# A change to a kernel

A Trainium2 kernel in Tile. Each change is traced through the code before it is run; then its result is given, and at the end why.

## The inputs

The reference program's inputs, by name, type and shape:

~~~text
L0_attn_x: float32 [2, 1024, 512]
L0_attn_ln_gamma: float32 [512]
L0_attn_ln_beta: float32 [512]
L0_attn_W_in: float32 [512, 8]
L0_attn_b_in: float32 [8]
L0_attn_decay_logit: float32 [8]
L0_attn_W_out: float32 [8, 512]
L0_attn_b_out: float32 [512]
L0_attn_D_skip: float32 [512]
L0_attn_W_down: float32 [512, 8]
L0_attn_b_down: float32 [8]
L0_attn_W_up: float32 [8, 512]
L0_attn_b_up: float32 [512]
L0_ffn_W1: float32 [2048, 512]
L0_ffn_W2: float32 [512, 2048]
L0_ffn_W3: float32 [2048, 512]
L1_attn_W_qkv: float32 [1536, 512]
L1_attn_b_qkv: float32 [1536]
L1_attn_W_out: float32 [512, 512]
L1_attn_b_out: float32 [512]
L1_ffn_w_gate: float32 [512, 2048]
L1_ffn_w_up: float32 [512, 2048]
L1_ffn_w_down: float32 [2048, 512]
~~~

## The kernel

This version passes the check below. Parts that the changes do not touch are left out, as marked.

~~~python
import math
from contextlib import ExitStack
import concourse.bass as bass
import concourse.tile as tile
from concourse import mybir
from concourse.masks import make_identity
from concourse._compat import with_exitstack
F32 = mybir.dt.float32
BF16 = mybir.dt.bfloat16
AF = mybir.ActivationFunctionType
ALU = mybir.AluOpType
PSUM = bass.MemoryType.PSUM
P = 128
B, S, D = 2, 1024, 512
N = B * S
TT = 512
NTT = N // TT
NJ = TT // P
KC = D // P
HID = 2048
G = 4
GW = HID // G
NC = HID // P
R = 8
NH, HD = 16, 32
HG = NH * HD // P
QT = S // P
# ... lines 28 to 30 left out
def two_layers(ctx: ExitStack, tc: tile.TileContext, t: dict, out: bass.AP):
    nc = tc.nc
    cst = ctx.enter_context(tc.tile_pool(name="cst", bufs=1))
    res = ctx.enter_context(tc.tile_pool(name="res", bufs=1))
    sm = ctx.enter_context(tc.tile_pool(name="sm", bufs=3))
    ps = ctx.enter_context(tc.tile_pool(name="ps", bufs=1, space=PSUM))
    def mark():
        return len(nc.cur_bb.bb.instructions)
    def in_program_order(start):
        engines = [e.engine for e in (nc.tensor, nc.vector, nc.scalar, nc.gpsimd)]
        last = {}
        for ins in nc.cur_bb.bb.instructions[start:]:
            if ins.engine in engines:
                if ins.engine in last:
                    tc.add_manual_dep(
# ... lines 46 to 49 left out
                        reason="program order",
# ... lines 51 to 54 left out
        return ps.tile([P, 2, 512], F32, tag=f"wide{which}", name=name)
    def ps_wide(name):
        nonlocal wides
        wides += 1
        return ps_pair(name, wides % 3)
    def ps_bank(name, which):
        return ps.tile([P, 512], F32, tag=f"bank{which}", name=name)
    def ps_tr(name):
        return ps_wide(name)[:, 0, :].rearrange("p (k c) -> p k c", c=P)
    x1 = {}
    def load_x(i):
        x1[i] = res.tile([P, NJ, D], F32, tag=f"x1_{i}", name=f"x1_{i}")
        for j in range(NJ):
            r = i * TT + j * P
            nc.sync.dma_start(out=x1[i][:, j, :], in_=t["x"][r : r + P, :])
    start0 = mark()
    load_x(0)
    ident = cst.tile([P, P], F32, name="ident")
    make_identity(nc, ident)
    bqk = cst.tile([P, 2 * HG], F32, name="bqk")
    bo = cst.tile([P, D], F32, name="bo_bc")
    mhalf = cst.tile([P, 4], F32, name="mhalf")
    nc.gpsimd.memset(mhalf, -0.5)
    def rstd(dst, var, name):
        n = var.shape[1]
        ve = sm.tile([P, 4], F32, tag="ve", name=f"ve_{name}")
        nc.vector.tensor_scalar_add(ve[:, :n], var, EPS)
        nc.gpsimd.tensor_tensor(dst, ve[:, :n], mhalf[:, :n], ALU.pow)
    def statistics(mv, rs, src, n, name):
        st = sm.tile([P, 4, 6], F32, tag="st", name=f"st_{name}")
        for j in range(n):
            nc.vector.bn_stats(st[:, j, :], src[:, j, :])
            nc.vector.bn_aggr(mv[:, j, :], st[:, j, :])
        rstd(rs, mv[:, :, 1], name)
    def offsets(nm, mv, rs):
        nc.vector.scalar_tensor_tensor(nm, mv[:, :, 0], -1.0, rs, ALU.mult, ALU.mult)
    def scaled(dst, src, nm, rs, j):
        nc.scalar.activation(
            dst, src, AF.Identity, scale=rs[:, j : j + 1], bias=nm[:, j : j + 1]
        )
    def transpose_rows(dst, src, j, banks, act):
        pts = [bank.rearrange("p (k c) -> p k c", c=P) for bank in banks]
        for m, pt in enumerate(pts):
            for k in range(KC):
                nc.tensor.transpose(pt[:, k, :], src[m][:, k * P : (k + 1) * P], ident)
        for m, pt in enumerate(pts):
            d = dst[:, :, (j + m) * P : (j + m + 1) * P]
            if act:
# ... lines 103 to 112 stand in the diff
            nc.vector.tensor_sub(tt[1], y[:, 2:, :], tt[0])
        def second():
            nc.vector.tensor_sub(tt[2], y[:, 2:, :], y[:, :2, :])
            nc.vector.tensor_sub(tt[3], x[:, 2:, :], tt[1])
        return tt, first, second
    def combine_w(pool, w1, w2, name):
        s = [
            pool.tile([P, 2, 2, P], F32, tag=f"s{m}", name=f"s{m}_{name}") for m in range(1, 5)
        ]
        nc.gpsimd.tensor_add(s[0], w2[:, :, :2, :], w2[:, :, 2:, :])
        nc.gpsimd.tensor_sub(s[1], s[0], w1[:, :, :2, :])
        nc.gpsimd.tensor_sub(s[2], w1[:, :, :2, :], w2[:, :, :2, :])
        nc.gpsimd.tensor_sub(s[3], w1[:, :, 2:, :], s[1])
        return s
    def products(pair, a, x, start=False, stop=False, of=(0, 1)):
        for m in of:
            for k in range(2):
                nc.tensor.matmul(
                    pair[:, m, :], a[:, m, k, :], x[:, k, :],
                    start=start and k == 0, stop=stop and k == 1, skip_group_check=True,
                )
    turns = 0
    def gate_up(pool, name, w1, w2, s, x, y, tt, h, hook, first=None, split=False):
        nonlocal turns
        e = [pool.tile([P, 2, TT], F32, tag=f"e{m}", name=f"e{m}_{name}") for m in range(1, 4)]
        pa, pc = (ps_pair(f"p{m}_{name}", (turns + m) % 3) for m in (0, 2))
        turns += 1
        def silu(m, i, gate):
            nc.scalar.activation(h(m, i), gate, AF.Silu)
        def up(m, i, lin):
            nc.vector.tensor_mul(h(m, i), h(m, i), lin)
        pb = None
        def other_half(of=(0, 1)):
            nonlocal pb
            if 0 in of:
                pb = ps_pair(f"p1_{name}", turns % 3)
            products(pb, w1[:, :, 2:, :], x[:, 2:, :], start=True, stop=True, of=of)
            if 1 in of:
                nc.vector.tensor_add(e[0], e[0], pb)
                hook(3)
# ... lines 153 to 155 left out
        if first:
            other_half()
            y, tt = first()
        products(pc, s[0], tt[0], start=True)
        hook(1)
        products(pa, s[1], tt[1])
        nc.scalar.copy(e[1], pa)
        hook(2)
        if not first:
            other_half((0,) if split else (0, 1))
        products(pa, s[2], tt[2])
# ... lines 167 to 174 left out
        products(pa, w2[:, :, 2:, :], tt[3], stop=True)
# ... lines 176 to 184 left out
    def down_by_seven(pool, hs, td, quarters_w, first_block, in_place=False):
        sd, banks, e1, u2 = {}, {}, {}, {}
        def quarters_h(n, half):
            h = hs[n].rearrange("p (q two) b n -> p q two b n", two=2)
            js = slice(half * TT // 2, (half + 1) * TT // 2)
            return [h[:, :, c, i, js] for i in range(2) for c in range(2)]
        def half_tile(tag, name):
            return pool.tile([P, 2, TT // 2], F32, tag=tag, name=name)
        def hidden_first(n, half, tags=("sd2", "sd3", "sd4")):
# ... lines 194 to 207 left out
        def product(n, half, m, bank=None, tags=("de1", "de2")):
            h11, h12, s1, h22 = quarters_h(n, half)
            w11, t3, w21, w22 = quarters_w(n)
            s2, s3, s4 = sd.get((n, half), (None,) * 3)
            t1, t2, t4, t3 = (td[n] + [t3])[:4]
            lhs, rhs = (
                (h11, w11), (s2, t2), (h12, w21), (s1, t1), (s3, t3), (s4, w22), (h22, t4)
            )[m]
            if m in (0, 1, 3, 4):
                if bank is None:
                    bank = ps_bank(f"d{m}_{n}_{half}", (m + half) % 2)
                banks[half, m % 2] = bank
            out_ = banks[half, m % 2].rearrange("p (j d) -> p j d", j=2)
            for j in range(2):
                for q in range(2):
                    nc.tensor.matmul(
                        out_[:, j, :], lhs[:, q, j * P : (j + 1) * P], rhs[:, q],
                        start=m in (0, 1, 3, 4) and j == q == 0, stop=j == q == 1,
                        skip_group_check=True,
# ... lines 227 to 240 left out
        def products_of(n, half):
            for m in range(7):
                yield product, n, half, m
                if m == 1:
                    yield add_u2, n, half, (0, 1), (1, 0)
                if m == 4:
                    yield add_u2, n, half, (1, 1)
        return hidden_first, hidden_last, product, products_of
    xt0, xt1 = {}, {}
    wqk = {}
    def load_qk(hg):
        wqk[hg] = res.tile([P, KC, 2, P], F32, tag="wqk", name=f"wqk_{hg}", bufs=2)
        for m in range(2):
            nc.sync.dma_start(
                out=wqk[hg][:, :, m, :],
                in_=t["WqkvT"][:, m * D + hg * P : m * D + (hg + 1) * P].rearrange(
# ... lines 257 to 259 left out
    with tc.tile_pool(name="a", bufs=1) as a:
        NU = NC // 2
        w13 = {}
        def load_w13(m):
            pool, tag = (a, "w13") if m // 2 % 2 else (res, "wqk")
            w13[m] = pool.tile([P, 2, KC, P], F32, tag=tag, name=f"w13_{m}", bufs=2)
# ... lines 266 to 287 left out
        def row(name):
            return a.tile([P, D], F32, tag="row", name=name, bufs=2)
# ... lines 290 to 296 left out
        nc.sync.dma_start(out=bqk, in_=t["bqk"])
        nc.sync.dma_start(out=bo, in_=t["bo"].partition_broadcast(P))
        now, turn = (0, 0), 0
        def two_banks(name):
            if now < (3, 0):
                return [ps_bank(f"{name}_{n}", n) for n in range(2)]
            pair = ps_pair(name, turns % 3)
            return [pair[:, n, :] for n in range(2)]
        def one_bank(name):
            nonlocal turn
            if now < (3, 0):
                turn += 1
                return ps_bank(name, turn % 2)
# ... lines 310 to 312 left out
        while step < P:
            nxt = a.tile([P, TT], F32, tag="rank", name=f"had{step}", bufs=2)[:, :P]
# ... lines 315 to 321 left out
        def fwht_rows(q, half):
# ... lines 323 to 325 left out
            for c in range(NC // 2 * half, NC // 2 * (half + 1), 4):
                bank = one_bank(f"pw_{q}_{c}")
                nc.tensor.matmul(bank, had, w2h[:, q, c : c + 4, :], start=True, stop=True)
                nc.scalar.activation(
                    w2x[q][0][:, c : c + 4, :].rearrange("p c d -> p (c d)"), bank,
# ... lines 331 to 397 left out
        def stats_tiles(name, *shape):
            return [sm.tile([P, NJ, *shape], F32, name=f"{name}_{i}", bufs=1) for i in range(NTT)]
# ... lines 400 to 412 left out
        def ln_scale(i, half, tag="z", dve=False):
# ... lines 414 to 429 left out
        def ln_turn(i, half):
            if half == 0:
                xt0[i] = res.tile([P, KC, TT], F32, tag=f"xt_{i}", name=f"xt0_{i}")
# ... lines 433 to 435 left out
        def ln_spread(i):
            s2[i] = sm.tile([P, NJ], F32, tag="s2", name=f"s2_{i}", bufs=4)
# ... lines 438 to 440 left out
        def to_rank(i, n):
# ... lines 442 to 444 left out
            sb = a.tile([P, TT], F32, tag="rank", name=f"rank{n}_{i}", bufs=2)
# ... lines 446 to 471 left out
        def scan(i):
            ht[i] = a.tile([P, TT], F32, tag="ht", name=f"ht_{i}", bufs=2)
            first = (i * TT) % S == 0
            nc.vector.tensor_tensor_scan(
                ht[i], decay.to_broadcast([P, TT]), us.pop(i),
                0.0 if first else ht[i - 1][:, TT - 1 : TT], ALU.mult, ALU.add,
            )
        def load_again(i, half):
            for j in (2 * half, 2 * half + 1):
                r = i * TT + j * P
# ... lines 482 to 490 left out
        def branch_out(i, half):
            banks = two_banks(f"pe_{i}_{half}")
            js = (2 * half, 2 * half + 1)
            for bank, j in zip(banks, js):
                rows = slice(32 * j, 32 * j + R + 2)
                nc.tensor.matmul(
                    bank, ht[i][rows, j * P : (j + 1) * P], wo_aug[rows, :], start=True, stop=True
                )
            for m, (bank, j) in enumerate(zip(banks, js)):
                y = ys[i, half][:, m, :]
                nc.vector.scalar_tensor_tensor(
                    y, y, s2[i][:, j : j + 1], bank, ALU.mult, ALU.add
# ... lines 503 to 539 left out
        mv1 = [sm.tile([P, NJ, 2], F32, name=f"mv1_{i}", bufs=1) for i in range(2)]
        rs1 = [sm.tile([P, NJ], F32, name=f"rs1_{i}", bufs=1) for i in range(2)]
# ... lines 542 to 553 left out
        def next_turn(i, half):
            if half == 0:
                xt1[i] = res.tile([P, KC, TT], F32, tag=f"xt_{i}", name=f"xt1_{i}")
            z = zs.pop((i, half))
            rows = [z[:, m, :] for m in range(2)]
            transpose_rows(xt1[i], rows, 2 * half, two_banks(f"pt_d{i}_{half}"), True)
        def mlp_out(i, half):
            banks = two_banks(f"acc_{i}_{half}")
            js = (2 * half, 2 * half + 1)
            for bank, j in zip(banks, js):
                rows = slice(32 * j, 32 * j + R + 1)
                nc.tensor.matmul(
                    bank, hf_t[i][rows, j * P : (j + 1) * P], wup_aug[rows, :],
                    start=True, stop=True,
                )
            for bank, j in zip(banks, js):
                r = x1[i][:, j, :]
                nc.vector.tensor_add(r, r, bank)
# ... lines 572 to 577 left out
        def down_weights(n, m):
            w11, w12, w21, w22 = quarters_w(n)
# ... lines 580 to 583 left out
            t1, t2, t4 = (v.rearrange("p q (s d) -> p q s d", s=2) for v in td[n])
            if m == 0:
                if n < NU // 2:
                    nc.gpsimd.tensor_sub(w12, w22, w12)
                nc.gpsimd.tensor_add(t2, w12, w11)
            elif m == 1:
                nc.gpsimd.tensor_sub(t1, w22, t2)
            else:
                nc.gpsimd.tensor_sub(t4, w21, t2)
# ... lines 593 to 596 left out
        def put0(n, at, *what):
            between.setdefault((n + at // 7, at % 7), []).append(what)
        for n in range(NU - 1):
# ... lines 600 to 605 left out
            for half, at in enumerate(places):
                put0(u, at[0] - half, hidden_first, n, half)
                for f, *args in products_of(n, half):
                    if f == down:
                        place = at[args[2]]
                    put0(u, place + (f != down), f, *args)
                    if f == down and args[2] == 0:
                        put0(u, place, hidden_last, n, half)
            for m, (k, f) in enumerate(((1, 1), (3, 1), (6, 1))):
                at = places[1][k] + f
                put0(u, at, down_weights, n + 1, m)
# ... lines 617 to 619 left out
        for half in range(2):
# ... lines 621 to 624 left out
        for q, places in enumerate(((2, 4), (5, 6), (10, 11), (12, 13))):
            for half, at in enumerate(places):
                put0(0, at, fwht_rows, q, half)
# ... lines 628 to 632 left out
        for i, steps in enumerate((
# ... lines 634 to 650 left out
        for i, steps in enumerate((
# ... lines 652 to 654 left out
        )):
            for k, n in enumerate(steps):
# ... lines 657 to 660 left out
        for half in range(2):
# ... lines 662 to 664 left out
        def keep_awake(n, what):
            bank = ps_pair(f"awake_{n}", 2)[:, 0, :P]
            for _ in range(n):
                nc.tensor.matmul(bank, ident, what, start=True, stop=True)
# ... lines 669 to 682 left out
        tt, next_tt, second = None, None, None
        def begin():
            nonlocal tt
            tt, make_first, second = combine_x(a, xt0[0], xt0[1], "a0")
            make_first()
            put0(0, 2, second)
            weights_of[0][2].extend(combine_w(a, *w_first, "a0"))
            return xt0[1], tt
# ... lines 691 to 694 left out
        ln_scale(1, 1, "t4")
# ... lines 696 to 700 left out
        for n in range(2 * NU):
            i0 = 2 * (n // NU)
            if n % 2 == 0:
                h = h0[n // 2] = a.tile([P, 4, 2, TT], F32, tag="h0", name=f"h0_{n}", bufs=2)
            if n == NU:
                tt = next_tt
                second()
            def hook(at):
                nonlocal now, second, next_tt
                now = n, at
                for f, *args in between.pop((n, at), ()):
                    f(*args)
                if at == 5 and n + 1 < 2 * NU:
                    weights_of[n + 1] = unit_weights(n + 1)
                if (n, at) == (NU - 1, 5):
                    next_tt, first, second = combine_x(a, xt0[2], xt0[3], "a1")
                    first()
            gate_up(
                a, f"a{n}", *weights_of[n], xt0[i0], xt0.get(i0 + 1), tt,
# ... lines 720 to 727 left out
        for f, *args in between.pop((2 * NU, 0), ()):
            f(*args)
        n, second_half = NU - 1, list(products_of(NU - 1, 1))
        for step in products_of(n, 0):
            for f, *args in (step, second_half.pop(0)):
                if f == down and args[2] == 0:
                    hidden_first(n, args[1], *([("", "e1", "t1")] if args[1] else []))
                if f == down and args[1] and args[2] in (0, 1, 3, 4):
                    f(*args, ps_wide(f"d{args[2]}_{n}")[:, 0, :], ("e2", "e3"))
                else:
                    f(*args)
                if f == down and args[2] == 0:
                    hidden_last(n, args[1])
    in_program_order(start0)
    first_gu = {}
    sums = ctx.enter_context(tc.tile_pool(name="sums", bufs=1))
    with tc.tile_pool(name="b", bufs=1, reuse_waits="tile") as b:
        qk = {
            (0, m): b.tile([P, S], F32, tag=f"qk{m}", name=f"qk{m}_0", bufs=3) for m in range(2)
        }
        vals = {(0, 0, 0): b.tile([P, D], F32, tag="v", name="v_0_0_0", bufs=12)}
        wv = b.tile([P, KC, D], F32, tag="wvo", name="wv")
# ... lines 750 to 764 left out
            out=allowed, in_=allowed, compare_op=ALU.is_ge, fill=0.0,
            base=0, pattern=[[1, P]], channel_multiplier=-1,
        )
        identb = b.tile([P, P], BF16, name="identb")
        nc.vector.tensor_copy(identb, ident)
        onesb = b.tile([P, P], BF16, name="onesb")
        nc.gpsimd.memset(onesb, 1.0)
        ones = b.tile([P, HD], F32, name="ones")
        nc.gpsimd.memset(ones, 1.0)
        parts3 = [b.tile([P, QT, 4, HD], BF16, name=f"parts_{i}") for i in range(2)]
        for z in parts3:
            nc.gpsimd.memset(z, 0.0)
        last_z = {}
        mv_l = [sm.tile([P, NJ, 2], F32, name=f"mv_l_{i}", bufs=1) for i in range(2)]
        rs_l, nm_l = (
            [sm.tile([P, NJ], F32, name=f"{n}_l_{i}", bufs=1) for i in range(2)]
            for n in ("rs", "nm")
        )
        def last_stats(i, j):
            st = sm.tile([P, 4, 6], F32, tag="st", name=f"st_l_{i}_{j}")
            nc.vector.bn_stats(st[:, 0, :], x1[i][:, j, :])
            nc.vector.bn_aggr(mv_l[i - 2][:, j, :], st[:, 0, :])
            if j % 2:
                js = slice(j - 1, j + 1)
                rstd(rs_l[i - 2][:, js], mv_l[i - 2][:, js, 1], f"l{i}_{j}")
        def last_norm(i, half):
            js = slice(2 * half, 2 * half + 2)
            nm, rs = nm_l[i - 2][:, js], rs_l[i - 2][:, js]
            offsets(nm, mv_l[i - 2][:, js], rs)
            z = last_z[i, half] = b.tile([P, 2, D], F32, tag="pt", name=f"z_{i}_{half}", bufs=5)
            for m in range(2):
                r = x1[i][:, 2 * half + m, :]
                scaled(z[:, m, :], r, nm, rs, m)
                nc.gpsimd.tensor_add(r, r, bo)
        def last_row(i, j):
            if j == 0:
                xt1[i] = res.tile([P, KC, TT], F32, tag=f"xt_{i}", name=f"xt1_{i}")
            transpose_rows(
                xt1[i], [last_z[i, j // 2][:, j % 2, :]], j,
                [ps_wide(f"pt_d{i}_{j}")[:, 0, :]], j % 2,
            )
# ... lines 806 to 819 stand in the diff
                    )
# ... lines 821 to 839 stand in the diff
                    vals[bb, n, j] = b.tile(
                        [P, D], F32, tag="v", name=f"v_{bb}_{n}_{j}", bufs=12
                    )
                nc.vector.tensor_add(vals[bb, n, j], pv, bv)
            return piece(
                f"pv_{bb}_{n}_{j}", lambda k: xt1[2 * bb + n][:, k, j * P : (j + 1) * P],
                lambda k: wv[:, k, :], done,
            )
        tops, negs = {}, {}
        def maxima(u, qt, c):
            q, k = qk[u, 0], qk[u, 1]
            if qt == 0:
                tops[u] = sm.tile([P, 2, QT, 4], F32, tag="tops", name=f"tops_{u}", bufs=2)
            e = min((qt + 1) * P - c * 512, 512)
            pair = [ps_wide(f"m_{u}_{qt}_{c}_{p}") for p in range(2)]
            for h in range(4):
                rows = slice(h * HD, (h + 1) * HD)
                nc.tensor.matmul(
                    pair[h // 2][:, h % 2, :e], q[rows, qt * P : (qt + 1) * P],
                    k[rows, c * 512 : c * 512 + e], start=True, stop=True,
                )
            for p in range(2):
                if c == qt // 4:
                    d = pair[p][:, :, e - P : e]
                    nc.vector.tensor_add(d, d, mask.unsqueeze(1).to_broadcast([P, 2, P]))
                nc.vector.tensor_reduce(
                    out=tops[u][:, c, qt, 2 * p : 2 * p + 2], in_=pair[p][:, :, :e],
                    axis=mybir.AxisListType.X, op=ALU.max,
                )
        left = {}
        def larger(u):
            top = tops[u][:, :, NJ:]
            nc.vector.tensor_tensor(top[:, 0], top[:, 0], top[:, 1], ALU.max)
        def shift_part(u, half, m):
            qs = slice(half * NJ, (half + 1) * NJ)
            if m == 0:
                left[u, half] = sm.tile([P, 2, NJ, 4], F32, tag="left", name=f"left_{u}_{half}")
            top = left[u, half][:, m - 1] if m else tops[u][:, 0, qs]
            z = parts3[u % 2][:, qs, :, m]
            nc.scalar.mul(z, top, -1.0)
            if m < 2:
                nc.gpsimd.tensor_add(left[u, half][:, m], top, z)
        def shift_rows(u, half):
# ... lines 883 to 889 left out
            negs[u, half] = b.tile([P, TT], BF16, tag="neg", name=f"neg_{u}_{half}", bufs=4)
            nc.vector.tensor_copy(negs[u, half], px[:, :NJ].rearrange("p t c -> p (t c)"))
        def idle_vector(u, j, kt):
            return per * u + 4 * j + kt + ahead >= len(second)
        def weights(u, j, kt):
            q, k, neg = qk[u, 0], qk[u, 1], negs[u, j]
# ... lines 896 to 911 left out
            got = []
            for p in range(2):
                if kt == 0:
                    pt = b.tile([P, 2, 512], F32, tag=f"acc{p}", name=f"acc_{name}_{p}", bufs=2)
                else:
                    pt = b.tile([P, 2, 512], F32, tag="pt", name=f"pt_{name}_{p}", bufs=5)
# ... lines 918 to 930 left out
                got.append(pt)
            return u, j, kt, s, got
        held, sums_of = {}, {}
        def gather(u, j, kt, s, pts):
            bb, hg = units[u]
            if kt == 0:
                held[u, j] = ps_bank(f"o_{u}_{j}", 0)
# ... lines 938 to 940 left out
            v = vals[bb, kt // NJ, kt % NJ][:, hg * P : (hg + 1) * P]
# ... lines 942 to 951 left out
            if last:
                att[u, j] = b.tile([P, 512], F32, tag="att", name=f"att_{u}_{j}", bufs=12)
                nc.scalar.copy(att[u, j], po)
        inv = {}
        def total(u, j):
            pw = ps_wide(f"w_{u}_{j}")[:, 0, :]
            for h in range(4):
                rows = slice(h * HD, (h + 1) * HD)
                nc.tensor.matmul(
                    pw[rows, :], ones, sums_of[u, j][h // 2][:, h % 2, :],
                    start=True, stop=True, tile_position=(0, h * HD),
                )
            inv[u, j] = b.tile([P, 512], F32, tag="inv", name=f"inv_{u}_{j}", bufs=1)
            nc.scalar.copy(inv[u, j], pw)
        def divide(u, j, q):
            r = inv[u, j][:, q * P : (q + 1) * P]
            nc.vector.reciprocal(r, r)
            if q == 3:
                nc.gpsimd.tensor_mul(att[u, j], att[u, j], inv[u, j])
        def load_out():
            nonlocal wout
            wout = b.tile([P, KC, D], F32, tag="wvo", name="wout")
            nc.sync.dma_start(out=wout, in_=t["WoutT"].rearrange("(k p) d -> p k d", p=P))
        def project_out(m):
            def done(po):
                r = x1[m // NJ][:, m % NJ, :]
                nc.vector.tensor_add(r, r, po)
            return piece(
                f"po_{m}",
                lambda k: att[m // QT * HG + k, m // NJ % 2][:, m % NJ * P : (m % NJ + 1) * P],
                lambda k: wout[:, k, :], done,
            )
        first = [
            (u, qt, c) for u in range(len(units)) for qt in range(QT) for c in range(qt // 4 + 1)
        ]
        second = [
            (u, j, kt) for u in range(len(units)) for j in range(2) for kt in range(4 * j + 4)
        ]
        per, ahead = len(second) // len(units), 13
        rest, fixed, middle, after = [], {}, {}, {}
        def put(n, *what):
            fixed.setdefault(n, []).append(what)
        def put_mid(n, *what):
# ... lines 995 to 1000 stand in the diff
                n = per * u - ahead + (3, 11)[half]
                if half and u == len(units) - 1:
                    n -= 1
                if half:
                    put(n + 1, larger, u)
                for m in range(3):
# ... lines 1007 to 1015 stand in the diff
                n = per * u + 8 * j + 7
                if (u, j) == (len(units) - 1, 0):
                    n -= 2
                if n < len(second):
                    sums_at.append((n, total, u, j))
                    for q in range(4):
                        put(n + q * 2 // 3, divide, u, j, q)
                else:
# ... lines 1024 to 1029 stand in the diff
            for j in range(2):
                put(2 * x + j - 12, last_stats, 2 + x // 2, 2 * (x % 2) + j)
                put(2 * x - 9, last_row, 2 + x // 2, 2 * (x % 2) + j)
            put(2 * x - 10, last_norm, 2 + x // 2, x % 2)
            rest.append((per, per * 4 + x, values(1, 0, x)))
            rest.append((per * 3 + 5 + x, per * 4 + 2 + x, values(1, 1, x)))
        put(per * 4 + 5, load_out)
        def load_first_gu(m):
            w = first_gu[0, m] = res.tile([P, 2, KC, P], F32, tag="wqk", name=f"gu_0_{m}", bufs=2)
            nc.sync.dma_start(out=w, in_=t["gu"][m])
        for m in range(2):
            put(per * 6, load_first_gu, m)
        for m in range(QT):
            lo, hi = (per * 5 + 6, per * 6 + 3) if m < NJ else (per * 6, per * 8 - 6)
            if m > NJ:
                lo = per * 8 - (18, 16, 14)[m - NJ - 1]
                hi = lo + 1
            rest.append((lo, hi, project_out(m)))
        for m in range(QT, QT + NJ):
            lo = len(second) - (3 if m == QT else 0)
            rest.append((lo, len(second) + 9, project_out(m)))
        def do_first(n):
            u, qt, c = first[n]
            maxima(u, qt, c)
        open_parts = []
        def one_part(n):
            if not open_parts:
                ready = [x for x in rest if x[0] <= n]
                if not ready:
                    return False
                x = min(ready, key=lambda x: x[1])
                rest.remove(x)
                open_parts.extend(x[2])
            f, *args = open_parts.pop(0)
            f(*args)
            return True
        def what_is_fixed(n):
            for f, *args in fixed.pop(n, ()):
                f(*args)
                if f == total:
                    for q in range(4):
                        put(n + 1, divide, *args, q)
        def late(n):
            return any(
                sum(len(x[2]) for x in rest if x[0] <= n and x[1] <= last) + len(open_parts)
# ... lines 1075 to 1085 stand in the diff
            now = weights(*second[n]) if n >= 0 else None
            for f, *args in middle.pop(n, ()):
                f(*args)
            if behind is not None:
                gather(*behind)
            behind = now
            for f, *args in after.pop(n, ()):
                f(*args)
            if n < 0:
                one_part(n)
            if n + ahead < len(first):
                do_first(n + ahead)
            if n >= 0 or n % 2:
                one_part(n)
            while late(n) and one_part(n):
                pass
            what_is_fixed(n)
        in_program_order(start)
# ... lines 1104 to 1112 stand in the diff
            n += 1
        for m in range(QT + NJ, N // P):
            for f, *args in project_out(m):
# ... lines 1116 to 1122 stand in the diff
            pb, g, half = units[n]
            for m in range(2):
                pool, tag = (c_, "w") if n % 2 else (res, "wqk")
                w = gu_w[n, m] = pool.tile([P, 2, KC, P], F32, tag=tag, name=f"gu_{n}_{m}", bufs=2)
                nc.sync.dma_start(out=w, in_=t["gu"][4 * g + 2 * half + m])
        hs, wd, td = {}, {}, {}
        def load_down(n):
            g = n % G
            wd[n] = c_.tile([P, 4, D], F32, tag="wd", name=f"wd_{n}", bufs=2)
            nc.sync.dma_start(
                out=wd[n],
                in_=t["down"][g * GW : (g + 1) * GW, :].rearrange("(p r) d -> p r d", r=4),
            )
        def quarters_w(n):
            w = wd[n].rearrange("p (q two) (e d) -> p q two e d", two=2, e=2)
            return [w[:, :, c, e, :] for c in range(2) for e in range(2)]
        def down_weights(n, last):
            w11, w12, w21, w22 = quarters_w(n)
            if not last:
                td[n] = [
                    c_.tile([P, 2, D // 2], F32, tag=f"td{m}", name=f"td{m}_{n}", bufs=2)
                    for m in (1, 2, 4)
                ]
                nc.gpsimd.tensor_sub(td[n][0], w12, w11)
                nc.gpsimd.tensor_sub(td[n][1], w22, td[n][0])
            else:
                if n < groups - 2:
                    nc.gpsimd.tensor_sub(w12, w22, w12)
                nc.gpsimd.tensor_sub(td[n][2], w21, td[n][1])
        def own_t3(n):
            td[n].append(c_.tile([P, 2, D // 2], F32, tag="td1", name=f"td3_{n}", bufs=2))
            nc.gpsimd.tensor_sub(td[n][3], quarters_w(n)[3], quarters_w(n)[1])
        def sparsify(n, half):
            name = f"{n}_{half}"
            h = hs[n][:, :, :, half * TT // 2 : (half + 1) * TT // 2]
            ab = c_.tile([P, 4, TT], F32, tag="ab", name=f"ab_{name}")
            pair = ab.rearrange("p (q two) n -> p q two n", two=2)
            hi = pair[:, :, 0]
            lo = c_.tile([P, 2, TT], F32, tag="lo", name=f"lo_{name}")
            first = c_.tile([P, 4, TT], BF16, tag="first", name=f"first_{name}")
            win = first.rearrange("p (q two) n -> p q two n", two=2)
            both = c_.tile([P, 2, TT], BF16, tag="both", name=f"both_{name}")
            way = c_.tile([P, TT], BF16, tag="way", name=f"way_{name}")
            wide = way.unsqueeze(1).to_broadcast([P, 2, TT])
            v = nc.vector
            yield nc.scalar.activation(ab.rearrange("p c (b n) -> p c b n", b=2), h, AF.Abs)
            yield v.tensor_tensor(lo, pair[:, :, 0], pair[:, :, 1], ALU.min)
            yield v.tensor_tensor(win[:, :, 0], pair[:, :, 0], pair[:, :, 1], ALU.is_ge)
            yield v.tensor_tensor(win[:, :, 1], pair[:, :, 0], pair[:, :, 1], ALU.is_lt)
            yield v.tensor_tensor(hi, pair[:, :, 0], pair[:, :, 1], ALU.max)
            yield v.tensor_tensor(both[:, 0], lo[:, 0], hi[:, 1], ALU.is_ge)
            yield v.tensor_tensor(both[:, 1], lo[:, 1], hi[:, 0], ALU.is_gt)
            yield v.tensor_sub(way, both[:, 0], both[:, 1])
            yield v.tensor_add(first[:, 0:2], first[:, 0:2], wide)
            yield v.tensor_sub(first[:, 2:4], first[:, 2:4], wide)
            for q in range(2):
                c = slice(2 * q, 2 * q + 2)
                f = first[:, c].rearrange("p c (b n) -> p c b n", b=2)
                yield v.scalar_tensor_tensor(h[:, c], f, 1.0, h[:, c], ALU.is_ge, ALU.mult)
        thinning = {}
        def some_steps(n, half, count):
            if (n, half) not in thinning:
                thinning[n, half] = sparsify(n, half)
            for _ in range(count):
                next(thinning[n, half])
        hidden_first, hidden_last, down, products_of = down_by_seven(
            c_, hs, td, quarters_w, lambda n: 2 * units[2 * n][0]
        )
        def store(n, half, i):
            if n % G == G - 1:
                block = 2 * units[2 * n][0] + i
                for j in (2 * half, 2 * half + 1):
                    r = block * TT + j * P
                    nc.sync.dma_start(out=out[r : r + P, :], in_=x1[block][:, j, :])
        between1, tail = {}, []
        def put1(n, at, *what):
            between1.setdefault((n + at // 7, at % 7), []).append(what)
        def sequence(n, half):
            for step in products_of(n, half):
                yield step
                if step[0] == down and step[3] > 4:
                    yield store, n, half, step[3] - 5
        def row_down(n, i, j):
            block = 2 * units[2 * n][0] + i
            count = 2 if (n, i, j) == (groups - 1, 1, 3) else 1
            for m in range(count):
                ds = slice(m * D // count, (m + 1) * D // count)
                bank = ps_wide(f"dr_{n}_{i}_{j}_{m}")[:, 0, ds]
                for r in range(4):
                    nc.tensor.matmul(
                        bank, hs[n][:, r, i, j * P : (j + 1) * P], wd[n][:, r, ds],
# ... lines 1214 to 1216 left out
                nc.vector.tensor_add(x, x, bank)
                if n % G == G - 1:
                    row = block * TT + j * P
                    nc.sync.dma_start(out=out[row : row + P, ds], in_=x)
        for n in range(groups - 1):
            end = n == groups - 2
            u = 2 * n + 2
            for half in range(2):
                for at, count in (((0, 2), (1, 5), (2, 5)), ((4, 1), (7, 4), (8, 4), (9, 3)))[half]:
                    put1(u, at, some_steps, n, half, count)
            for last in range(2):
                put1(u - 1, 3 + last, down_weights, n, last)
            for half, at in enumerate(((8, 11),) if end else (range(4 + (n == 0), 11 + (n == 0)), range(11, 18))):
                steps = list(sequence(n, half))
                for place in at:
                    put1(u, place, *steps.pop(0))
                    while steps and steps[0][0] != down:
                        put1(u, place + 1, *steps.pop(0))
# ... lines 1235 to 1246 left out
            ((1, 1),), ((1, 2),), ((1, 2),), ((1, 2),), ((1, 3),),
        ]
        def go_on():
            for half, count in steps.pop(0) if steps else ():
                tail.append((some_steps, n, half, count))
        behind_last, tail = tail, []
        go_on()
        for what in behind_last:
            if what[0] == down and rows:
                tail.append(rows.pop(0))
                go_on()
            tail.append(what)
            if what[0] == down:
                go_on()
        for half in range(2):
            for j in (2 * half, 2 * half + 1):
                for i in range(2):
                    tail.append((row_down, n, i, j))
                    go_on()
        tt, next_tt, second = first_tt, None, None
        s_of = {}
        def unit_sums(n):
            s_of[n] = combine_w(c_, gu_w[n, 0], gu_w[n, 1], f"c{n}")
        for n, (pb, g, half) in enumerate(units):
            i0 = 2 * pb
            x, y = xt1[i0], xt1[i0 + 1]
            if n == 0:
                load_gu(1)
                load_down(0)
                unit_sums(0)
            elif n == len(units) // 2:
                tt = next_tt
                second()
            if half == 0:
                h = hs[n // 2] = c_.tile([P, 4, 2, TT], F32, tag="h", name=f"h_{n}", bufs=2)
            def hook(at):
                nonlocal tt, next_tt, second
                for f, *args in between1.pop((n, at), ()):
                    f(*args)
                if at == 5 and n + 1 < len(units):
                    unit_sums(n + 1)
# ... lines 1288 to 1294 stand in the diff
                lambda m, i: h[:, 2 * half + m, i, :], hook, split=n < 3 or n == len(units) - 2,
            )
            if n + 2 < len(units):
                load_gu(n + 2)
        for f, *args in tail:
            f(*args)
    in_program_order(start2)
def kernel(**inputs):
    import numpy as np
    import concourse.bacc as bacc
    from concourse.bass_utils import run_bass_kernel_spmd
    v = {name: np.asarray(a) for name, a in inputs.items()}
    def thin(w):
        return w.reshape(KC, P, R).transpose(1, 0, 2)
    def by_member(w):
        return w.reshape(D, G, P, 4).transpose(0, 1, 3, 2).reshape(D, HID)
    def cols(w):
        return w.reshape(KC, P).T
    def at_groups(rows, fill=0.0):
        m = np.full((4, 32) + rows.shape[1:], fill, np.float32)
        m[:, : len(rows)] = rows
        return m.reshape((P,) + rows.shape[1:])
    def chunks(w):
        return w.reshape(NC, P, KC, P).transpose(0, 3, 2, 1)
    b_qkv = v["L1_attn_b_qkv"]
    row = np.ones((R + 2, D), np.float32)
    row[R + 1] = v["L0_attn_D_skip"]
    given = {
        "x": v["L0_attn_x"].reshape(N, D),
        "gamma": v["L0_attn_ln_gamma"],
        "dskip": v["L0_attn_D_skip"],
        "gcol": cols(v["L0_attn_ln_gamma"]),
        "bcol": cols(v["L0_attn_ln_beta"]),
        "dcol": cols(v["L0_attn_D_skip"]),
        "W_io": np.concatenate([thin(v["L0_attn_W_in"]), thin(v["L0_attn_W_down"])], 2),
        "b_io": np.concatenate([v["L0_attn_b_in"], v["L0_attn_b_down"]]),
        "decay": at_groups(v["L0_attn_decay_logit"].reshape(R, 1), -1e4),
        "Wo_aug": at_groups(
            np.concatenate(
                [v["L0_attn_W_out"], v["L0_attn_b_out"][None], v["L0_attn_ln_beta"][None]]
            )
# ... lines 1336 to 1341 left out
        "bqk": b_qkv[: 2 * D].reshape(2 * HG, P).T,
# ... lines 1343 to 1364 left out
    return r.results[0]["out_x"].reshape(B, S, D)
~~~

## The check

Each version is built for the chip and then run in the instruction-level simulator with its race detector on. The run must end, and the outputs must be finite and agree with the reference within bounds. A version can fail by a data race, a semaphore race, a deadlock, NaN or inf, wrong values, a read of memory that it has not written, or a refusal by the build. The simulator fills memory that was never written with NaN and refuses most reads of bytes that still belong to an earlier tile. Tile gives a tile its slot at its first write; tiles of one tag take their slots in the order in which the code first writes them, while other ready work may be reordered; a deadlock over slots is found when the kernel is built.

## Change 1, to the kernel above

~~~diff
--- before.py
+++ after.py
@@ -103,10 +103,12 @@
                 nc.scalar.copy(d, pt)
             else:
                 nc.vector.tensor_copy(d, pt)
-    def combine_x(pool, x, y, name):
-        tt = [
+    def three_sums(pool, name):
+        return [
             pool.tile([P, 2, TT], F32, tag=f"t{n}", name=f"t{n}_{name}") for n in (1, 2, 4)
         ]
+    def combine_x(pool, x, y, name):
+        tt = three_sums(pool, name)
         tt.insert(2, y[:, :2, :])
         def first():
             nc.vector.tensor_sub(tt[0], y[:, :2, :], x[:, :2, :])
@@ -806,14 +808,16 @@
         att = {}
         units = [(bb, hg) for bb in range(B) for hg in range(HG)]
         alone = 0
+        def next_bank(name):
+            nonlocal alone
+            if alone is not None:
+                alone += 1
+            return ps_bank(name, 1 if alone is None else alone % 2)
         def piece(name, lhs, rhs, done):
             got = []
             def part(n):
                 if n == 0:
-                    nonlocal alone
-                    if alone is not None:
-                        alone += 1
-                    got.append(ps_bank(name, 1 if alone is None else alone % 2))
+                    got.append(next_bank(name))
                 for k in (2 * n, 2 * n + 1):
                     nc.tensor.matmul(
                         got[0], lhs(k), rhs(k), start=(k == 0), stop=(k == KC - 1)
@@ -821,19 +825,72 @@
                 if n:
                     done(got[0])
             return [(part, 0), (part, 1)]
-        def project(u, m, n):
+        tts = {}
+        def input_sums(bb):
+            x, y = xt1[2 * bb], xt1[2 * bb + 1]
+            t1, t2, t4 = three_sums(sums, f"b{bb}")
+            t3 = [b.tile([P, TT], F32, tag="att", name=f"t3{k}_{bb}", bufs=12) for k in range(2)]
+            tts[bb] = [t1, t2, t3, t4]
+            e = nc.gpsimd if bb else nc.vector
+            yield e.tensor_sub(t1, y[:, :2, :], x[:, :2, :])
+            yield e.tensor_sub(t2, y[:, 2:, :], t1)
+            yield [e.tensor_sub(t3[k], y[:, 2 + k, :], y[:, k, :]) for k in range(2)]
+            yield e.tensor_sub(t4, x[:, 2:, :], t2)
+        def own_place():
+            y = xt1[3]
+            nc.gpsimd.tensor_sub(y[:, :2, :], y[:, 2:, :], y[:, :2, :])
+            tts[1][2] = y[:, :2, :]
+        def project(u):
             bb, hg = units[u]
-            def done(pq):
-                if (u, m) not in qk:
-                    qk[u, m] = b.tile([P, S], F32, tag=f"qk{m}", name=f"qk{m}_{u}", bufs=3)
+            got = {}
+            order = (1, 0, 2, 5, 3, 6, 4) if u == 0 else range(7)
+            def place(m, n):
+                return qk[u, m][:, n * TT : (n + 1) * TT]
+            def first(m, n, bank):
                 nc.scalar.activation(
-                    qk[u, m][:, n * TT : (n + 1) * TT], pq, AF.Identity,
-                    bias=bqk[:, m * HG + hg : m * HG + hg + 1],
-                )
-            return piece(
-                f"pq_{u}_{m}_{n}", lambda k: wqk[hg][:, k, m, :],
-                lambda k: xt1[2 * bb + n][:, k, :], done,
-            )
+                    place(m, n), bank, AF.Identity, bias=bqk[:, m * HG + hg : m * HG + hg + 1]
+                )
+            def more(m, n, bank):
+                nc.vector.tensor_add(place(m, n), place(m, n), bank)
+            def weight_sums(w11, w21, w22):
+                got[2], got[3] = (
+                    sums.tile([P, 2, P], F32, tag=f"sq{n}", name=f"sq{n}_{u}") for n in (2, 3)
+                )
+                nc.gpsimd.tensor_sub(got[3], w11, w21)
+                nc.gpsimd.tensor_add(w21, w21, w22)
+                nc.gpsimd.tensor_sub(got[2], w21, w11)
+            def part(n):
+                x, y = xt1[2 * bb], xt1[2 * bb + 1]
+                t1, t2, t3, t4 = tts[bb]
+                w11, w12, w21, w22 = (
+                    wqk[hg][:, 2 * e : 2 * e + 2, m, :] for m in range(2) for e in range(2)
+                )
+                if n == order[0]:
+                    if (u, 0) not in qk:
+                        for m in range(2):
+                            qk[u, m] = b.tile([P, S], F32, tag=f"qk{m}", name=f"qk{m}_{u}", bufs=3)
+                    weight_sums(w11, w21, w22)
+                chain = "bbaaaacc"[n + 1]
+                lhs = (w12, w11, got[2], got[3], w22, w21, w12)[n]
+                rhs = (x[:, 2:, :], x[:, :2, :], t2, t3, t4, t1, y[:, 2:, :])[n]
+                start, stop = n in (0, 1, 5), n in (0, 4, 6)
+                if start:
+                    got[chain] = next_bank(f"pq_{u}_{chain}")
+                for k in range(2):
+                    nc.tensor.matmul(
+                        got[chain], lhs[:, k, :], rhs[k] if type(rhs) is list else rhs[:, k, :],
+                        start=start and k == 0, stop=stop and k == 1, skip_group_check=True,
+                    )
+                do, *at = (
+                    (more, 0, 0), (more, 0, 0), (first, 0, 1), (more, 1, 1), (first, 1, 0),
+                    (more, 1, 1), (more, 0, 1),
+                )[n]
+                if n == order[0] or n == 3 and not got.get("c") or n == 5 and u == 0:
+                    do = first
+                do(*at, got[chain])
+                if n == 0:
+                    nc.gpsimd.tensor_sub(w12, w12, got[2])
+            return [(part, n) for n in order]
         def values(bb, n, j):
             def done(pv):
                 if (bb, n, j) not in vals:
@@ -995,6 +1052,11 @@
             middle.setdefault(n, []).append(what)
         def put_after(n, *what):
             after.setdefault(n, []).append(what)
+        second_sums = []
+        def next_sums():
+            if not second_sums:
+                second_sums.append(input_sums(1))
+            next(second_sums[0])
         sums_at = []
         for u in range(len(units)):
             for half in range(2):
@@ -1007,9 +1069,10 @@
                     put_mid(n + 2 + m, shift_part, u, half, m)
                 put_after(n + 5, shift_rows, u, half)
             if u:
-                lo = per * (u - 2) - 1 if u > 1 else -ahead
-                for x in range(4):
-                    rest.append((lo, per * u - ahead - 1, project(u, x // 2, x % 2)))
+                lo = max(per * (u - 2) - 1, -ahead)
+                if u == HG:
+                    lo += 3
+                rest.append((lo, per * u - ahead - 1, u))
             if u > 1:
                 put(max(per * (u - 2) - 4, -ahead), load_qk, units[u][1])
             for j in range(2):
@@ -1024,6 +1087,10 @@
                     put(len(second) + 1, total, u, j)
         for what in sums_at:
             put_after(*what)
+        rest = [(lo, hi, project(u)) for lo, hi, u in rest]
+        for n in (0, 1, 4, 5):
+            put(per * 2 + n, next_sums)
+        put(per * 4 + 4, own_place)
         for x in range(4):
             rest.append((-ahead, x, values(0, 0, x)))
             rest.append((-ahead, 7 + x, values(0, 1, x)))
@@ -1075,11 +1142,12 @@
                 > last - n
                 for last in {x[1] for x in rest}
             )
-        for x in range(4):
-            for f, *args in project(0, x // 2, x % 2):
-                f(*args)
         behind = None
         start = mark()
+        for _ in input_sums(0):
+            pass
+        for f, n in project(0):
+            f(n)
         for n in range(-ahead, len(second)):
             if n == 0:
                 alone = None
@@ -1104,9 +1172,7 @@
         gather(*behind)
         alone = 0
         n = len(second)
-        first_tt, *make = combine_x(sums, xt1[0], xt1[1], "c0")
-        for m, f in enumerate(make):
-            put(n + 5 + m, f)
+        first_tt = tts[1]
         while rest or open_parts or fixed:
             one_part(n)
             what_is_fixed(n)
@@ -1116,7 +1182,7 @@
                 f(*args)
     start2 = mark()
     with tc.tile_pool(name="c", bufs=1, reuse_waits="tile") as c_:
-        units = [(pb, g, half) for pb in range(2) for g in range(G) for half in range(2)]
+        units = [(pb, g, half) for pb in (1, 0) for g in range(G) for half in range(2)]
         groups = len(units) // 2
         gu_w = dict(first_gu)
         def load_gu(n):
@@ -1288,7 +1354,7 @@
                 if at == 5 and n % 2 == 0 and n:
                     load_down(n // 2)
                 if at == 5 and n == len(units) // 2 - 1:
-                    next_tt, first, second = combine_x(sums, xt1[2], xt1[3], "c1")
+                    next_tt, first, second = combine_x(sums, xt1[0], xt1[1], "c1")
                     first()
             gate_up(
                 c_, f"c{n}", gu_w.pop((n, 0)), gu_w.pop((n, 1)), s_of.pop(n), x, y, tt,
~~~

### Trace

1. Hunks in order.
 - `three_sums` is split out of `combine_x`; same tags t1, t2, t4.
 - `next_bank` is split out of `piece`; it picks PSUM tag bank0 or bank1 from `alone`.
 - `input_sums`, `own_place`: tiles t1, t2, t4 in `sums`, two t3 tiles in tag "att" of `b`; `own_place` overwrites `xt1[3][:, :2, :]`.
 - `project(u)`: seven products, PSUM chains a, b, c, in-place changes to `wqk`, tiles sq2 and sq3, writes to `qk[u, 0]` and `qk[u, 1]`.
 - `next_sums`; one `rest` entry per unit, replaced later by `project(u)`; `put` of the sums and of `own_place`.
 - Unit 0's projection moves behind `start = mark()`, after `input_sums(0)`.
 - `first_tt = tts[1]`; the last part's units run pb 1 first, and the later `combine_x` takes `xt1[0], xt1[1]`.

2. `three_sums`: `combine_x` still inserts `y[:, :2, :]` at position 2 of [t1, t2, t4]. The list is the same as before.

3. Is the algebra of `project` right? Let x1, x2, y1, y2 be the halves over k. t1 = y1-x1, t2 = y2-t1, t3 = y2-y1, t4 = x2-t2. On the weights, `got[3]` = w11-w21, then w21 becomes w21+w22 (s1), and `got[2]` = s1-w11 (s2). After product 0, w12 becomes w12-s2.
 - Q of x: w12·x2 + w11·x1, products 0 and 1. Correct.
 - Chain a after product 3: w11·x1 + s2·t2 + (w11-w21)·t3 = w21·x1 + w22·t2. Adding w22·t4 gives w21·x1 + w22·x2, K of x. Adding s1·t1 instead gives w21·y1 + w22·y2, K of y.
 - Q of y: w11·x1 + s2·t2 + s1·t1 + (w12-s2)·y2 = w11·y1 + w12·y2.
 The formulas hold.

4. Which chain does each product use? `"bbaaaacc"[n + 1]` gives n=0 b, n=1 to 4 a, n=5 and 6 c. `start` is set for n in (0, 1, 5), so each chain opens exactly once.

5. Is each bias added once? For u > 0, n=0 writes (0,0) with `first`, n=2 writes (0,1), n=3 writes (1,1) because "c" is not in `got`, and n=4 writes (1,0). For u=0, n=1 writes (0,0), n=2 writes (0,1), n=5 writes (1,1) by `n == 5 and u == 0`, n=4 writes (1,0), and n=3 falls to `more`. One `first` reaches each quarter in both orders.

6. Does reading chain a in mid-chain do harm? The Trainium skill (PSUM page) allows a synchronised read of a partial sum in the middle of a group, and only the chain's first matmul clears the bits. Chain a writes one [P, 512] region, a full bank, with k=0 alone starting. Sums survive the reads.

7. Bank assignment, ordinary trip, u=1 and later where `alone is None`: always bank1. b opens and is read at n=0; a opens at n=1 and is last read at n=4; c opens at n=5. Each chain ends before the next opens. While `alone` counts, those lifetimes are also disjoint, so any parity works.

8. Bank assignment, first trip, u=0. The order is `(1, 0, 2, 5, 3, 6, 4)`. The printed lines show `alone = 0` just before `next_bank`, and nothing calls `next_bank` before `project(0)`: `values` only builds closures and `input_sums(0)` uses no bank.
 - n=1: `alone` 1, chain a takes 1 % 2 = bank1.
 - n=0: `alone` 2, chain b takes bank0, closed at once.
 - n=2: chain a goes on in bank1, read by `first(0, 1)`.
 - n=5: `alone` 3, chain c takes 3 % 2 = bank1.
 Is chain a finished by then? No: n=3 and n=4 still write and read `got["a"]`.

9. Could a second slot or a reordering save it? `ps` has `bufs=1` and `ps_bank` gives the tag `bank{which}` without its own bufs. The three wide pairs take 6 banks and the two single tags 2, the whole 8. So bank1 has one slot. Chain c's first write waits for the release of chain a's tile, which needs all accessors of a, including `more(1, 1)` at n=3 and the n=4 matmul with its `first(1, 0)`. `more(1, 1)` does `tensor_add(place, place, bank)` on `qk[0, 1][:, 512:1024]`, whose initial write is `first(1, 1)` at n=5, reading chain c. The cycle is: c's write → release of a → `more` on a → `first` from c → c's write. It consists of data dependencies and one slot, so no schedule breaks it. `in_program_order(start)` additionally fixes the n=5 matmul ahead of n=3 on TensorE.

10. Does something refuse the build earlier? `nonlocal alone` is legal in `next_bank`; `e.tensor_sub` on GpSimd takes SBUF operands only; `more` on VectorE has one PSUM input and one SBUF input; `rest[k]`-style lists are handled by `type(rhs) is list`. `sq2` and `sq3` are [P, 2, P] fp32, 1 KiB each per partition, 2 KiB together; a space total cannot be formed from the printed lines.

11. `own_place` at per*4+4 = 52 overwrites `xt1[3]`'s first half (per = 12). `values(1, 1, 3)` reads that half, with lo = 44 and hi = 53. Whether it is always traced before trip 52's `what_is_fixed` depends on the queue: the nominal deadline is one trip later than the overwrite, so wrong values are possible there. Full resolution needs the walk of `one_part`, and it comes far behind step 9.

12. Last part: `first_tt = tts[1]` holds [t1, t2, y2-y1, t4] for blocks 2 and 3, while the third sum in `gate_up` is used as `tt[2]` with s[2] and has been rewritten by `own_place` to y2-y1, as `second` does in `combine_x`. Units begin with pb 1, which matches.

13. Weighing. The bank1 cycle of step 9 is certain and is met in the first projection of the attention part. The possible late read in step 11 would only show in a run that got past the build. The forecast is that the slot scheduler finds chain c waiting for chain a for ever: a deadlock when the kernel is built.

Verdict before the run: it deadlocks (chance of passing: 4 in 100).

### Result

The version deadlocked.

~~~text
DeadlockException: Deadlock detected!
Tile wqk_2_3282 (needed by I-3283, InstDMACopy from kernel.py::256) is waiting for a slot of tag 'wqk' of pool 'res' (bufs=2); all of that tag's slots are held by wqk_0_2838, wqk_1_2841.
Tile wout_5474 (needed by I-5475, InstDMACopy from kernel.py::1031) is waiting for a slot of tag 'wvo' of pool 'b' (bufs=1); all of that tag's slots are held by wv_2955.
Tile sq3_1_3026 (needed by I-3027, InstTensorTensor from kernel.py::859) is waiting for a slot of tag 'sq3' of pool 'sums' (bufs=1); all of that tag's slots are held by sq3_0_2994.
Tile pq_0_c_3010 (needed by I-3011, InstMatmult from kernel.py::880) is waiting for a slot of tag 'bank1' of pool 'ps' (bufs=1); all of that tag's slots are held by pq_0_a_2998.
If the tiles on a line above must be live at the same time, raise bufs= for their tag or give some of them another tag.
  line 1428, in kernel: with tile.TileContext(nc) as tc:
~~~

## Trying a fix

Steps 8 and 9 found it: pq_0_c waits for bank1, held by pq_0_a; wqk_2, wout and sq3_1 queue behind. The line is unit 0's order. With unit 0's interleaving kept, a repair must put chains a and c in different banks; opening b first does.

~~~diff
--- before.py
+++ after.py
@@ -844,5 +844,5 @@
             bb, hg = units[u]
             got = {}
-            order = (1, 0, 2, 5, 3, 6, 4) if u == 0 else range(7)
+            order = (0, 1, 2, 5, 3, 6, 4) if u == 0 else range(7)
             def place(m, n):
                 return qk[u, m][:, n * TT : (n + 1) * TT]
~~~

Chain b now takes bank1 and closes, a takes bank0, and c takes bank1 after b's only read. Product 0 writes quarter (0, 0) with first and product 1 adds, as in later units. The count of banks stays three, so later parity is unchanged. By the queue walk values(1, 1, 3) ends near trip 49, before own_place at 52. Left are space totals and left-out lines, a small risk. Chance of passing: 88 in 100.

The patched version passed the check.

The run confirms that opening b first ends the stop in the build, and that the outputs then agree with the reference; the patched version was not run on a chip. The patch cures the fault for the check. It gives up only product 1's place ahead of product 0. The choice of bank at the `next_bank` call was another place to mend. The forecast's "The count of banks stays three" is false: three allocations share two banks.

## Why change 1 failed

The deciding rule comes from the message: a tile waits while its tag's only slot is held. The rest is data order in the code, where a chain that must be read again after a newer chain's first write cannot share that chain's single bank. Before the change each `piece` had one chain, read by `done` in its last part, unit 0's pieces were issued one after another, and `one_part` emptied `open_parts` before it opened another piece, so no two such chains were open together.

On a chip. The build stops while the instructions are being ordered, so no program exists and nothing reaches a chip.

The trace in hindsight. The forecast was right, and by the real cause.
Step 10 is false in one quotation: "`rest[k]`-style lists" is not in the code, which has `rhs[k] if type(rhs) is list`.
Step 11 left open whether `own_place` overwrites `xt1[3]` before the last `values` read. The patched version has the same `own_place` and passed. The printed code settles the doubt, so the step's "wrong values are possible there" is false. In trip 52 the loop `while late(n) and one_part(n)` runs before `what_is_fixed(n)`. As long as `values(1, 1, 3)` stands in `rest`, its two parts exceed 53 - 52 = 1, so the loop goes on until the piece is opened. `one_part` runs the first part of a piece as soon as it opens it, so a part left over can only be the second one, which reads k = 2 and 3 and not the half that `own_place` overwrites.
The algebra of step 3 and the bias count of step 5 hold when recounted.

To carry over. When a change interleaves accumulation chains whose tiles share PSUM slots, walk the actual issue order and list which chains are still open at each new allocation, and in which slot. Where the new chain needs the slot of an open one, check whether any use of the open chain must come after the new chain's first write, through a value that the new chain produces or through a fixed order on an engine.
